# A change to a kernel

A Trainium2 kernel in raw Bass. Each change is traced through the code before it is run; then its result is given, and at the end why.

## The inputs

From the reference program:

~~~python
kernel_name = 'mk_decoder_preln_d2_seqx_r8_b347c3'
~~~

The reference program's inputs, by name, type and shape:

~~~text
x: float32 [16, 128, 256]
ctx_2048: float32 [16, 128, 256]
mask_BxS2_bk0: bool [16, 128]
L0_attn_w_qkv: float32 [768, 256]
L0_attn_b_qkv: float32 [768]
L0_attn_w_o: float32 [256, 256]
L0_attn_b_o: float32 [256]
L0_xattn_ssm_kernel: float32 [16, 256]
L0_xattn_D: float32 [16]
L0_ffn_router_w: float32 [8, 256]
L0_ffn_w1: float32 [8, 256, 256]
L0_ffn_v1: float32 [8, 256, 256]
L0_ffn_w2: float32 [8, 256, 256]
L0_ffn_shared_gate: float32 [256, 256]
L0_ffn_shared_up: float32 [256, 256]
L0_ffn_shared_down: float32 [256, 256]
L1_attn_Wq: float32 [256, 256]
L1_attn_bq: float32 [256]
L1_attn_Wk: float32 [256, 256]
L1_attn_bk: float32 [256]
L1_attn_Wv: float32 [256, 256]
L1_attn_bv: float32 [256]
L1_ffn_w1: float32 [1024, 256]
L1_ffn_b1: float32 [1024]
L1_ffn_ln_g: float32 [1024]
L1_ffn_ln_b: float32 [1024]
L1_ffn_w2: float32 [256, 1024]
L1_ffn_b2: float32 [256]
~~~

## The kernel

This version passes the check below. Parts that the changes do not touch are left out, as marked.

~~~python
from contextlib import ExitStack
import concourse.bass as bass
from concourse import mybir
from concourse.bass import ds
P = 128
NB = 16
D = 256
KT = D // P
NH = 16
HD = D // NH
GR = 4
GH = NH // GR
VW = 32
NE = 8
NI = 256
# ... lines 16 to 18 left out
INNER = 1024
# ... lines 20 to 22 left out
ATT_SCALE = float(HD) ** -0.5
F32 = mybir.dt.float32
# ... lines 25 to 30 left out
AX = mybir.AxisListType
def wait(eng, sem, value):
    if isinstance(value, int) and value <= 0:
        return
    eng.wait_ge(sem, value)
def there(t):
    return not isinstance(t, int) or 0 <= t < NB
# ... lines 38 to 48 left out
def upto(n):
    return min(n, NB) if isinstance(n, int) else n
class Stage:
    def __init__(self, tensor, scalar, vector, gpsimd, x_ready=None, sync=None, summed=None,
                 scattered=None, zeroed=None, pool_zero=None, sync_weights=None, weights=None,
                 beside=None, done=None, mask=None, follow=None, start=None, early=None):
# ... lines 55 to 58 left out
        self.beside, self.done, self.mask, self.follow = beside, done, mask, follow
        self.start, self.early = start, early
def build(nc, a, out, stages=6):
    ctx = ExitStack()
    with ctx:
        def sb(name, cols, dt=F32, rows=P):
            return ctx.enter_context(nc.sbuf_tensor(name, [rows, cols], dt))[:, :]
        def sem(name):
            return ctx.enter_context(nc.semaphore(name))
        x = sb("x", NB * D)
        xnT_all = sb("xnT_all", KT * NB * P)
        xn_all = sb("xn_all", NB * D)
        wide = sb("wide", NB * INNER)
        w_ex = wide[:, 0:KT * NE * 3 * NI]
        outT = wide[:, KT * NE * 3 * NI:]
        ctx_sb = sb("ctx_sb", NB * D)
        ctxT = sb("ctxT", KT * NB * P)
        w_qkv = [sb(f"w_qkv{n}", KT * 3 * D) for n in range(2)]
        w_o = sb("w_o", KT * D)
        w_sh = sb("w_sh", KT * 3 * D)
        WORK = 6144
        work = sb("work", WORK)
        BESIDE = 4672
        beside_xn = work[:, BESIDE:BESIDE + 2 * D]
        ffn_cols = sb("ffn_cols", 32)
        mem_cols = sb("mem_cols", 8 + NB)
        norm_buf = [{"bn": sb(f"bn{k}", 2 * 6), "mv": sb(f"mv{k}", 2 * 2),
                     "var_eps": sb(f"var_eps{k}", 2), "rstd": sb(f"rstd{k}", 2)} for k in range(2)]
# ... lines 87 to 93 stand in the diff
        tick_act = sb("tick_act", 1)
        tick_pool = sb("tick_pool", 2)
        ident = sb("ident", P)
        row_bias = sb("row_bias", 3 * D)
        rw = sb("rw", KT * NE)
        SMALL = 2048
        small = sb("small", SMALL)
        tri = sb("tri", P)
        tri_bf = sb("tri_bf", P, BF16)
        ones_bf = sb("ones_bf", P, BF16)
        slot_iota = sb("slot_iota", NS + NE + NE * NE)
        psum = ctx.enter_context(nc.psum_tensor("ps", [P, 8 * 512], F32))[:, :]
        ps = [psum[:, k * 512:(k + 1) * 512] for k in range(8)]
        kt_x = lambda ap, n: ap.rearrange("p (c n) -> p c n", n=n)
        xnT_all3 = kt_x(xnT_all, NB * P)
        outT3 = kt_x(outT, NB * P)
        ctxT3 = kt_x(ctxT, NB * P)
        ctxR3 = kt_x(xn_all, NB * P)
        w_qkv3 = [kt_x(w, 3 * D) for w in w_qkv]
        w_o3 = kt_x(w_o, D)
        w_sh_gu = kt_x(w_sh[:, 0:KT * 2 * D], 2 * D)
        w_sh_d = kt_x(w_sh[:, KT * 2 * D:], D)
        w_ex_gu = kt_x(w_ex[:, 0:KT * NE * 2 * NI], NE * 2 * NI)
        w_ex_d = kt_x(w_ex[:, KT * NE * 2 * NI:], NE * D)
        rw3 = kt_x(rw, NE)
# ... lines 119 to 138 left out
        front_sem = [{k: sem(f"front{n}_" + k) for k in (
            "bn_done", "stats", "eps_done", "rstd", "xn", "xnT_ps", "xnT")} for n in range(2)]
        class Front:
            def __init__(self, which, tiles_before, x_ready, own_x=False, copies_before=None, xn=xn):
                self.base = tiles_before
                self.base_T = tiles_before if copies_before is None else copies_before
# ... lines 145 to 150 left out
                self.xn, self.xnT_ps, self.xnT = sems["xn"], sems["xnT_ps"], sems["xnT"]
# ... lines 152 to 167 left out
        def front_rstd(pool, f, t, u):
            pool.wait_ge(f.stats, f.base + t + 1)
            pool.tensor_tensor(f.var_eps[u], f.var[u], powers[:, 1:2], ALU.add
                               ).then_inc(f.eps_done, 1)
            pool.wait_ge(f.eps_done, f.base + t + 1)
            pool.tensor_tensor(f.rstd_v[u], f.var_eps[u], powers[:, 0:1], ALU.pow
                               ).then_inc(f.rstd, 1)
# ... lines 175 to 183 left out
        def front_transpose(pe, f, t, u, bank):
            pe.wait_ge(f.xn, f.base + t + 1)
            wait(pe, f.xnT, f.base_T + t)
            for c in range(KT):
                mm = pe.transpose(bank[:, c * P:(c + 1) * P],
                                  f.xn_buf[:, u * D + c * P:u * D + (c + 1) * P], ident)
            mm.then_inc(f.xnT_ps, 1)
        def front_copy(act, f, t, u, bank, free, freed):
            act.wait_ge(f.xnT_ps, f.base + t + 1)
            wait(act, free, freed)
            act.copy(slot2(xnT, u, D), bank[:, 0:D]).then_inc(f.xnT, 1)
        att_sem = {k: sem("att_" + k) for k in (
            "qv_ps", "v_ps", "k_ps", "q_sb", "k_sb", "v_sb", "s_ps", "mx", "sub", "exp", "pT_ps", "pT",
            "pv", "oT", "ot_ps", "rsum", "att", "attT_ps", "attT", "o_ps", "x_bias", "x_new", "ones")}
        def attention(layer, x_ready, before, beside, follow):
            f = Front(0, 2 * NB * layer, x_ready, copies_before=2 * NB * layer)
            s = att_sem
            B = NB * layer
            o = 0
            prob = [work[:, r * 512:(r + 1) * 512] for r in range(GR)]
            o += GR * 512
            qT = [kt_x(work[:, o + u * D:o + (u + 1) * D], P) for u in range(2)]
            o += 2 * D
            va = [work[:, o + u * NH * VW:o + (u + 1) * NH * VW].rearrange("p (h w) -> p h w", w=VW)
                  for u in range(2)]
            o += 2 * NH * VW
            att = work[:, o:o + D]
            o += D
            attT = kt_x(work[:, o:o + D], P)
            o += D
            oT = work[:, o:o + 512]
            o += 512
# ... lines 216 to 236 stand in the diff
                wait(pe, s["pT"], 4 * B + 4 * t + r)
                for h in range(GH):
                    mm = pe.transpose(T[:, h * P:(h + 1) * P], prob[r][:, h * P:(h + 1) * P],
                                      ident)
                mm.then_inc(s["pT_ps"], 1)
            def pe_pv(pe, t, u):
                pe.wait_ge(s["pT"], 4 * B + 4 * (t + 1))
                pe.wait_ge(s["v_sb"], B + t + 1)
                wait(pe, s["att"], B + t)
                for r in range(GR):
                    for k in range(GH):
                        mm = pe.matmul(O[VW * k:VW * k + VW, r * P:(r + 1) * P], va[u][:, GH * r + k, :],
                                       probT[r][:, k * P:(k + 1) * P], start=True, stop=True,
                                       skip_group_check=True)
                mm.then_inc(s["pv"], 1)
            def pe_o_turn(pe, t):
                pe.wait_ge(s["oT"], B + t + 1)
                for r in range(GR):
                    mm = pe.transpose(OT[:, r * P:(r + 1) * P], oT[:, r * P:(r + 1) * P], ident)
                mm.then_inc(s["ot_ps"], 1)
            def pe_q(pe, t, u):
# ... lines 258 to 289 stand in the diff
            def pe_out(pe, t):
                pe.wait_ge(s["attT"], 2 * (t + 1))
                wait(pe, s["x_new"], B + t)
                for c in range(KT):
                    mm = pe.matmul(M[:, 0:D], attT[:, c, :], w_o3[:, c, :], start=(c == 0),
                                   stop=(c == KT - 1), skip_group_check=True)
# ... lines 296 to 339 stand in the diff
            def tensor(pe):
                pe.wait_ge(ident_loaded, 16)
                before(pe)
                front_transpose(pe, f, 0, 0, X)
# ... lines 344 to 350 stand in the diff
            def act_exp(act, t, g):
                act.wait_ge(s["sub"], 2 * B + 2 * t + g + 1)
                act.activation(prob2[g], prob2[g], ACT.Exp, scale=ATT_SCALE).then_inc(s["exp"], 1)
            def act_copy(act, t, r):
                act.wait_ge(s["pT_ps"], 4 * B + 4 * t + r + 1)
                wait(act, s["pv"], B + t)
# ... lines 357 to 370 stand in the diff
                wait(act, s["ot_ps"], B + t)
                act.copy(oT, O).then_inc(s["oT"], 1)
            def act_attT(act, t):
                act.wait_ge(s["attT_ps"], t + 1)
                wait(act, s["o_ps"], t)
                for c in range(KT):
# ... lines 377 to 403 stand in the diff
                before(act)
# ... lines 405 to 432 stand in the diff
                dve.reciprocal(rsum, O3[:, :, HD]).then_inc(s["rsum"], 1)
                dve.wait_ge(s["rsum"], B + t + 1)
                if layer == 0:
                    wait(dve, s["attT_ps"], t)
                else:
                    wait(dve, s["x_new"], B + t)
                dve.tensor_tensor(att.rearrange("p (h w) -> p h w", w=HD), O3[:, :, 0:HD],
                                  rsum.unsqueeze(2).broadcast_to([P, NH, HD]),
                                  ALU.mult).then_inc(s["att"], 1)
            def dve_x(dve, t):
                dve.wait_ge(s["x_bias"], B + t + 1)
                dve.wait_ge(s["o_ps"], t + 1)
                dve.tensor_tensor(tile_of(x, t), tile_of(x, t), M[:, 0:D], ALU.add
                                  ).then_inc(s["x_new"], 1)
            def pool_x(pool, t):
                pool.wait_ge(s["x_bias"], B + t + 1)
                pool.wait_ge(s["att"], B + t + 1)
                pool.tensor_tensor(tick_pool[:, 0:1], powers[:, 0:1], powers[:, 1:2], ALU.add
                                   )
                pool.tensor_tensor(tile_of(x, t), tile_of(x, t), att, ALU.add
                                   ).then_inc(s["x_new"], 1)
            def dve_body(dve, t, u, i):
# ... lines 455 to 475 stand in the diff
                for t in range(2):
                    front_stats(dve, f, t, t)
                    front_xn(dve, f, t, t)
                    beside("dve", dve, t - 2)
                for u in range(2):
                    dve.memset(va[u], 1.0).then_inc(s["ones"], 1)
                dve.wait_ge(cols_loaded, 32)
                dve_keys(dve, 0, 0)
# ... lines 484 to 491 stand in the diff
                        pool.wait_ge(rows_loaded, 16)
# ... lines 493 to 498 stand in the diff
            def gpsimd(pool):
                pool.wait_ge(powers_loaded, 16)
                front_rstd(pool, f, 0, 0)
                front_rstd(pool, f, 1, 1)
                beside("pool", pool, -1)
                pipeline(pool, lambda t, u, i: pool_body(pool, t, u, i), ahead=2, behind=BEHIND, first=6,
                         beside=lambda t: beside("pool", pool, t))
            return Stage(tensor=tensor, scalar=scalar, vector=vector, gpsimd=gpsimd,
                                   x_ready=lambda eng, t: wait(eng, s["x_new"], B + t + 1))
        def convolution(x_ready, before):
            f = Front(1, 0, x_ready, own_x=True, xn=beside_xn)
            s = {k: sem(f"conv_{k}") for k in (
                "toep0", "toep1", "kv", "conv", "prod", "sum")}
            kv = [kt_x(ctxT[:, u * 2048:(u + 1) * 2048], 1024) for u in range(2)]
            toep = [kt_x(small[:, 800 + u * 512:800 + (u + 1) * 512], D) for u in range(2)]
            prod = [ctx_sb[:, u * 1024:(u + 1) * 1024] for u in range(2)]
            def beside(name, eng, t, u, step, X=None, KO=None):
# ... lines 516 to 521 left out
                if name == "pool" and there(n):
                    front_rstd(eng, f, n, 1 - u)
                if name == "pe" and step == 0 and there(m):
                    front_transpose(eng, f, m, u, X)
                if name == "act" and step == 1 and there(m):
                    eng.wait_ge(f.xnT_ps, m + 1)
                    eng.copy(xnT_all3[:, :, ds(m * P, P)], kt_x(X[:, 0:D], P)).then_inc(f.xnT, 1)
                if name == "pe" and step == "X read":
                    wait(eng, f.xnT, upto(t - 3))
# ... lines 531 to 544 left out
            def pe_blocks(pe, u, blocks):
                for o in blocks:
                    lt, half = o // 2, o % 2
                    for c in range(1 - lt, KT):
                        mm = pe.matmul(ps[4 * u + o], toep[u][:, c, lt * P:(lt + 1) * P],
                                       kv[u][:, c, half * 512:(half + 1) * 512],
                                       start=(c == 1 - lt), stop=(c == KT - 1),
                                       skip_group_check=True)
# ... lines 553 to 560 left out
            def tensor(pe):
                before(pe)
                pe.wait_ge(f.xnT, NB)
# ... lines 564 to 576 left out
            def pool_kv(pool, h, u, guard):
                src = ctxR3.rearrange("p c (b n) -> p c b n", n=P)
                for c in range(KT):
                    chan = src[:, c, :, ds(h * CD, CD)]
                    pool.tensor_tensor(
                        kv[u][:, c, :].rearrange("p (b i j) -> p b i j", i=CD, j=CD),
                        chan.unsqueeze(3).broadcast_to([P, NB, CD, CD]),
                        chan.unsqueeze(2).broadcast_to([P, NB, CD, CD]),
# ... lines 585 to 594 left out
            def dve_prod(dve, h, u, lt):
                q = xnT_all3[:, lt, :].rearrange("p (b n) -> p b n", n=P)[:, :, ds(h * CD, CD)]
                both = psum[:, (4 * u + 2 * lt) * 512:(4 * u + 2 * lt + 2) * 512]
                dve.wait_ge(s["sum"], 2 * h + lt + 1)
                dve.wait_ge(s["conv"], 4 * h + 2 * lt + 2)
                dve.tensor_tensor(prod[lt].rearrange("p (b j i) -> p b j i", i=CD, j=CD),
                                  both.rearrange("p (b j i) -> p b j i", i=CD, j=CD),
                                  q.unsqueeze(2).broadcast_to([P, NB, CD, CD]),
                                  ALU.mult).then_inc(s["prod"], 1)
            def dve_sum(dve, h, lt):
                dst = outT3[:, lt, :].rearrange("p (b n) -> p b n", n=P)
                dve.wait_ge(s["prod"], 2 * h + lt + 1)
                dve.tensor_reduce(dst[:, :, ds(h * CD, CD)],
                                  prod[lt].rearrange("p (b j i) -> p b j i", i=CD, j=CD),
                                  AX.X, ALU.add).then_inc(s["sum"], 1)
            def vector(dve):
                dve.wait_ge(f.xnT, f.base_T + NB)
# ... lines 612 to 618 left out
            return Stage(follow=beside, sync=sync, tensor=tensor, scalar=scalar, vector=vector,
                                   gpsimd=gpsimd, summed=s["sum"], early=(pe_early, pool_early))
        def experts(conv_done, beside_slots):
# ... lines 622 to 649 left out
            mx, m2, gate_e, gate, posf = cut(16), cut(16), cut(16), cut(16), cut(16)
# ... lines 651 to 656 left out
            RANK, COUNT, lg = ps[2][:, 0:P], ps[3][:, 0:NE], ps[3][:, 0:NB * NE]
            def act_route(act, t, u, i):
                if there(t - 2):
                    act.wait_ge(f.xnT_ps, f.base + t - 1)
                    act.copy(xnT_all3[:, :, ds((t - 2) * P, P)], kt_x(ps[2][:, 0:D], P)
                             ).then_inc(f.xnT, 1)
            def pe_route(pe, t, u, i):
                if there(t):
                    wait(pe, s["x_conv"], t - 1)
                    for c in range(KT):
                        mm = pe.transpose(ps[u][:, c * P:(c + 1) * P], outT3[:, c, t * P:(t + 1) * P], ident)
                    mm.then_inc(s["o_ps"], 1)
                if there(t - 2):
                    pe.wait_ge(f.xn, f.base + t - 1)
                    wait(pe, f.xnT, f.base_T + t - 2)
                    for c in range(KT):
                        mm = pe.transpose(ps[2][:, c * P:(c + 1) * P],
                                          xn_all[:, (t - 2) * D + c * P:(t - 2) * D + (c + 1) * P], ident)
                    mm.then_inc(f.xnT_ps, 1)
                if there(t - 3):
                    pe.wait_ge(f.xnT, f.base_T + t - 2)
# ... lines 678 to 681 left out
            def dve_route(dve, t, u, i):
                if there(t):
                    dve.wait_ge(s["o_ps"], t + 1)
                    dve.tensor_tensor(tile_of(x, t), tile_of(x, t), ps[u][:, 0:D],
# ... lines 686 to 689 left out
            def pool_route(pool, t, u, i):
                if there(t):
                    front_rstd(pool, f, t, u)
            def dve_positions(dve):
# ... lines 694 to 698 left out
                bc = lambda ap: ap.unsqueeze(2).broadcast_to([P, NB, NE])
                rows = lambda ap, k: ap.unsqueeze(1).broadcast_to([P, k, NE])
                dve.wait_ge(s["lg_ps"], NB)
                step(dve.tensor_reduce(mx, te(lg), AX.X, ALU.max))
                step(dve.tensor_tensor(te(eq), te(lg), bc(mx), ALU.is_equal))
                step(dve.tensor_tensor(te(pr), te(eq), rows(prefer, NB), ALU.mult))
                step(dve.tensor_reduce(m2, te(pr), AX.X, ALU.max))
# ... lines 706 to 710 left out
                step(dve.tensor_tensor(te(slot_prod), rows(slots_of, NE), te(lower), ALU.mult))
                step(dve.tensor_reduce(first_slot, te(slot_prod), AX.X, ALU.add))
                step(dve.tensor_scalar(first_row, first_slot, float(P), None, ALU.mult))
                step(dve.tensor_tensor(te(val), te(RANK), rows(first_row, NB), ALU.add))
                step(dve.tensor_tensor(te(val), te(val), te(onehot), ALU.mult))
                step(dve.tensor_reduce(posf, te(val), AX.X, ALU.add))
                dve.tensor_copy(pos, posf).then_inc(s["pos"], 1)
                step(dve.tensor_tensor(te(cmp), slot_no.unsqueeze(2).broadcast_to([P, NS, NE]),
                                       rows(first_slot, NS), ALU.is_ge))
                step(dve.tensor_reduce(esum, te(cmp), AX.X, ALU.add))
# ... lines 721 to 738 left out
            def pe_half(pe, n, p, kt):
                c, k = p // 2, p % 2
                if kt == 0:
                    pe.wait_ge([s["sh_silu"], s["sh_h"]][k], 2 * n + c + 1)
                    if p == 0:
                        pe.wait_ge(f.xnT, f.base_T + 4 * n + 4)
                mm = pe.matmul(ps[4 + p], w_sh_gu[:, kt, k * D + c * P:k * D + (c + 1) * P],
                               xnT_all3[:, kt, ds(n * 512, 512)],
                               start=(kt == 0), stop=(kt == KT - 1), skip_group_check=True)
# ... lines 748 to 756 left out
            def act_piece(act, n, p):
                if p % 2 == 0:
# ... lines 759 to 761 left out
                    act.activation(sh_silu[c], ps[4 + p], ACT.Silu).then_inc(s["sh_silu"], 1)
            def dve_piece(dve, n, p):
                if p % 2 == 1:
# ... lines 765 to 767 left out
                    dve.tensor_tensor(sh_h[:, ds(n * 1024 + c * 512, 512)], sh_silu[c], ps[4 + p],
# ... lines 769 to 779 left out
            def pe_shared(pe, first, last):
                for n in range(first // 4, last // 4):
                    for j in range(4):
                        pe.wait_ge(s["sh_h"], 2 * n + 4)
                        pe.wait_ge(s["x_shared"], 4 * n + j + 1)
                        for c in range(KT):
                            mm = pe.matmul(ps[j % 2][:, 0:D], sh_h[:, n * 1024 + c * 512 + j * P:n * 1024 + c * 512 + (j + 1) * P],
                                           w_sh_d[:, c, :], start=(c == 0), stop=(c == KT - 1))
                        mm.then_inc(s["sh_y"], 1)
            def dve_shared(dve, first, last):
                with dve.Fori(first // 4, last // 4) as n:
                    for j in range(4):
                        dve.wait_ge(s["sh_y"], 4 * n + j + 1)
                        dve.tensor_tensor(tile_of(x, 4 * n + j), tile_of(x, 4 * n + j), ps[j % 2][:, 0:D],
# ... lines 794 to 815 left out
            def pe_turn_slot(pe, t, u, i):
                pe.wait_ge(s[f"xs{u}"], 16 * (i + 1))
                wait(pe, s["xsT"], t)
                for c in range(KT):
                    mm = pe.transpose(ps[4][:, c * P:(c + 1) * P], xs[u][:, c * P:(c + 1) * P], ident)
                mm.then_inc(s["xsT_ps"], 1)
            def pe_slot(pe, t, u, i):
# ... lines 823 to 829 left out
                if in_range(t - 1):
                    pe.wait_ge(s["h"], t)
                    wait(pe, s["hT"], t - 1)
                    for c in range(KT):
                        mm = pe.transpose(ps[5][:, c * P:(c + 1) * P], h[1 - u][:, c * P:(c + 1) * P], ident)
# ... lines 835 to 853 left out
            def act_turn(act, t, u):
                act.wait_ge(s["xsT_ps"], t + 1)
                wait(act, s["gu"], t - 1)
                act.copy(xsT[u], ps[4][:, 0:D]).then_inc(s["xsT"], 1)
            def act_slot(act, t, u, i):
                if in_range(t + 1):
                    act_turn(act, t + 1, 1 - u)
                if in_range(t - 1):
                    act.wait_ge(s["hT_ps"], t)
                    wait(act, s["y_ps"], t - 2)
                    act.copy(hT[1 - u], ps[5][:, 0:D]).then_inc(s["hT"], 1)
                if in_range(t):
                    act.wait_ge(s["gu"], t + 1)
                    wait(act, s["h"], t - 1)
                    act.activation(silu[u], ps[u][:, 0:NI], ACT.Silu).then_inc(s["silu"], 1)
            def dve_slot(dve, t, u, i):
                if in_range(t):
                    dve.wait_ge(s["silu"], t + 1)
                    wait(dve, s["hT_ps"], t - 1)
                    dve.tensor_tensor(h[u], silu[u], ps[2 + u][:, 0:NI], ALU.mult).then_inc(s["h"], 1)
                if in_range(t - 1):
# ... lines 875 to 877 left out
                    dve.tensor_copy(y[1 - u], ps[6 + 1 - u][:, 0:D]).then_inc(s["y"], 1)
# ... lines 879 to 882 left out
            def pool_zero(pool):
                pool.memset(zeros, 0.0).then_inc(s["zero"], 1)
                pool.wait_ge(s["zero"], 1)
                pool.dma_start(sorted_x.rearrange("(s p) d -> p s d", p=P),
                               zeros.unsqueeze(1).broadcast_to([P, NS, D])).then_inc(s["zeroed"], 16)
# ... lines 888 to 942 left out
            def scalar(act):
                act.wait_ge(conv_done, 2 + 2 * CH)
                act.copy(tick_act, powers[:, 1:2]).then_inc(s["sh_silu"], 2)
# ... lines 946 to 948 left out
                act.activation(gate_e, mx, ACT.Exp, scale=-1.0).then_inc(s["gate_exp"], 1)
# ... lines 950 to 985 left out
        def memory_attention(x_ready):
# ... lines 987 to 992 left out
            bias = xnT_all[:, 2048:4096]
# ... lines 994 to 1006 left out
            def mask(dve, t):
                if t == 0:
                    dve.wait_ge(s["mask_loaded"], 16)
                    dve.tensor_scalar(bias, mask8, -1.0, NEG, ALU.add, ALU.mult).then_inc(s["mask"], 1)
# ... lines 1011 to 1013 left out
            def on_pe(pe, t, u, step, X, KO):
# ... lines 1015 to 1022 left out
                if step == 1 and there(m):
                    pe.wait_ge(f.xnT, f.base_T + m + 1)
                    wait(pe, s["masked"], m)
                    wait(pe, s["x_new"], t - 4)
                    for c in range(KT):
                        mm = pe.matmul(KO[:, D:D + P], xnT2[:, (1 - u) * D + c * P:(1 - u) * D + (c + 1) * P],
                                       ctxT3[:, c, ds(m * P, P)], start=(c == 0), stop=(c == KT - 1),
                                       skip_group_check=True)
                    mm.then_inc(s["s_ps"], 1)
                if step == 3 and there(p):
                    pe.wait_ge(s["pT"], p + 1)
                    wait(pe, s["masked"], upto(t - 2))
                    wait(pe, s["x_new"], p)
                    pe.matmul(KO[:, D:2 * D], probT[u], tile_of(ctx_sb, p), start=True, stop=True,
                              skip_group_check=True).then_inc(s["r_ps"], 1)
                if step == "X read":
                    wait(pe, f.xnT, f.base_T + upto(t - 2))
                    wait(pe, s["pT"], upto(t - 3))
            def on_act(act, t, u, step, X):
                m, p = t - 3, t - 4
                if step == 1:
                    if there(p):
                        act.wait_ge(s["pT_ps"], p + 1)
                    if there(m):
                        act.wait_ge(f.xnT_ps, f.base + m + 1)
                        wait(act, s["s_ps"], m - 1)
                        act.copy(slot2(xnT2, 1 - u, D), X[:, 0:D]).then_inc(f.xnT, 1)
                    if there(p):
                        wait(act, s["r_ps"], p - 1)
                        act.copy(probT[u], X[:, D:D + P]).then_inc(s["pT"], 1)
# ... lines 1053 to 1058 left out
            def on_dve(dve, t, u, step, KO):
# ... lines 1060 to 1067 left out
                if step == 2 and there(m):
                    dve.wait_ge(s["s_ps"], m + 1)
# ... lines 1070 to 1101 left out
        def feed_forward(x_ready, before):
# ... lines 1103 to 1114 left out
            rows = xn_all[:, 0:3 * INNER]
# ... lines 1116 to 1123 left out
            qT = [work[:, 3072 + u * 512:3072 + (u + 1) * 512].bitcast(BF16) for u in range(2)]
# ... lines 1125 to 1131 left out
            def sync(sp):
                sp.wait_ge(s["w_done"], 2)
                sp.dma_start(rows, a["ffn_rows"].partition_broadcast(P)).then_inc(s["rows_loaded"], 16)
# ... lines 1135 to 1149 left out
            def pe_weights(pe, t):
                if t == 2:
# ... lines 1152 to 1154 left out
                    pe.matmul(ps[7][:, D:D + 2], ones, wabs, start=True, stop=True).then_inc(s["w_tot"], 1)
# ... lines 1156 to 1211 left out
            def pool_unscale(pool, t, u, k, read):
                wait(pool, *read)
# ... lines 1214 to 1223 left out
            def act_first(act, t, u, i):
                if there(t + 1):
                    act_squares(act, t + 1, 1 - u)
                if there(t - 2):
# ... lines 1228 to 1230 left out
                    act.copy(tick_act, c_eps)
# ... lines 1232 to 1234 left out
                if there(t):
                    act.wait_ge(s["qT_ps"], t + 1)
                    wait(act, s["h_ps"], 2 * (t - 1))
                    act.activation(qT[u][:, 0:D], TB[u][:, 0:D], ACT.Identity, bias=c_nmagic
                                   ).then_inc(s["qT"], 1)
            def pe_first(pe, t, u, i):
                if there(t):
                    pe.wait_ge(s["rounded"], t + 1)
                    wait(pe, s["qT"], t - 1)
# ... lines 1244 to 1247 left out
                if there(t - 1):
# ... lines 1249 to 1253 left out
                    pe.wait_ge(s["qT"], t)
                    for j in range(2):
                        for c in range(KT):
                            mm = pe.matmul(HB[1 - u][j], qT[1 - u][:, c * P:(c + 1) * P],
# ... lines 1258 to 1260 left out
            def dve_abs(dve, t, u):
                dve.wait_ge(f.xn, f.base + t + 1)
                wait(dve, s["largest"], t - 1)
                dve.tensor_reduce(absmax[u], slot2(xn, u, D), AX.X, ALU.max,
# ... lines 1265 to 1283 left out
            def pool_first(pool, t, u, i):
                if there(t):
                    pool_factors(pool, t, u, 0)
                if there(t + 2):
                    front_rstd(pool, f, t + 2, u)
# ... lines 1289 to 1295 left out
            TB2 = [[ps[0], ps[7]], [ps[5], ps[6]]]
            Y = [ps[1], ps[2]]
# ... lines 1298 to 1300 left out
            def act_var(act, t, u):
                act.activation(junk, Ht(t), ACT.Square, scale=INNER ** -0.5, bias=nmean32[u],
                               accum_out=var[u]).then_inc(s["var"], 1)
            def act_int(act, t, u, half):
                act.activation(qT[u][:, half * 512:(half + 1) * 512], TB2[u][half], ACT.Identity,
                               bias=c_nmagic).then_inc(s["qT"], 1)
            def act_second(act, t, u, i):
# ... lines 1308 to 1313 left out
                if there(t + 1):
                    act.copy(tick_act, c_eps)
# ... lines 1316 to 1323 left out
                if there(t):
# ... lines 1325 to 1327 left out
                    act.copy(tick_act, c_eps)
                    act.activation(junk, Ht(t), ACT.Square, scale=INNER ** -0.5, accum_out=ms[u]
                                   ).then_inc(s["squares"], 1)
            def pe_second(pe, t, u, i):
                if there(t - 2):
                    pe.wait_ge(s["qT"], NB + 2 * (t - 1))
                    wait(pe, s["x_new"], t - 3)
                    for c in range(8):
                        mm = pe.matmul(Y[u][:, 0:D], qT[u][:, c * P:(c + 1) * P], wq[1][:, c, :],
                                       start=(c == 0), stop=(c == 7))
                    mm.then_inc(s["y_ps"], 1)
                if there(t - 1):
                    pe.wait_ge(s["rounded"], NB + t)
                    wait(pe, s["qT"], NB + 2 * (t - 2))
# ... lines 1342 to 1345 left out
            def dve_second(dve, t, u, i):
# ... lines 1347 to 1366 left out
                if there(t):
# ... lines 1368 to 1370 left out
                    dve.tensor_reduce(absmax[u], Ht(t), AX.X, ALU.max, apply_absolute_value=True
# ... lines 1372 to 1421 left out
            def start(name, eng, t):
# ... lines 1423 to 1428 left out
                if name == "pool" and t == NB:
                    front_rstd(eng, f, 0, 0)
# ... lines 1431 to 1436 left out
                if name == "pool" and t == NB + 1:
                    front_rstd(eng, f, 1, 1)
# ... lines 1439 to 1451 left out
        def sync_loads(sp):
# ... lines 1453 to 1458 left out
            sp.dma_start(w_qkv3[0], cp(a["w_qkv0"])).then_inc(attn_loaded[0], 16)
            for dst, src in ((qk_cols, a["bias_cols"]), (of_head, a["of_head"])):
# ... lines 1461 to 1463 left out
            sp.dma_start(w_o3, cp(a["w_o"])).then_inc(w_o_loaded, 16)
# ... lines 1465 to 1472 left out
            sp.dma_start(w_qkv3[1], cp(a["w_qkv1"])).then_inc(attn_loaded[1], 16)
# ... lines 1474 to 1493 left out
        nothing = lambda eng: None
# ... lines 1495 to 1502 left out
        attn0 = attention(0, x0_ready, nothing, first_stores, lambda *v, **k: conv.follow(*v, **k))
# ... lines 1504 to 1518 left out
        attn1 = attention(1, moe.x_ready, slots_and_context, around, lambda *v, **k: memory.follow(*v, **k))
# ... lines 1520 to 1523 left out
        def _(sp):
# ... lines 1525 to 1528 left out
            result = kt_x(outT if stages == 2 else x, D)
# ... lines 1530 to 1553 left out
        def _(dve):
            dve.memset(tick_act, 0.0).then_inc(tick_made, 1)
            for stage in every:
                stage.vector(dve)
        @block.tensor
        def _(pe):
            for stage in every:
                stage.tensor(pe)
def layouts(v):
    import numpy as np
    f = {k: np.asarray(w) for k, w in v.items()}
    cols = lambda b: b.reshape(-1, P).T
# ... lines 1566 to 1577 stand in the diff
        "shared_gu": np.concatenate([f["L0_ffn_shared_gate"].T, f["L0_ffn_shared_up"].T], 1),
        "shared_d": f["L0_ffn_shared_down"].T,
        "expert_gu": np.concatenate([f["L0_ffn_w1"], f["L0_ffn_v1"]], 2).transpose(1, 0, 2).reshape(D, -1),
        "expert_d": f["L0_ffn_w2"].transpose(1, 0, 2).reshape(NI, -1),
        "mask": f["mask_BxS2_bk0"].reshape(1, -1).view(np.int32),
        "ffn_w1": f["L1_ffn_w1"].T, "ffn_w2": f["L1_ffn_w2"].T,
# ... lines 1584 to 1590 stand in the diff
    }
    return {k: np.ascontiguousarray(w) for k, w in m.items()}
def kernel(**inputs):
    import numpy as np
    import concourse.bacc as bacc
    from concourse.bass_utils import run_bass_kernel_spmd
    nc = bacc.Bacc("TRN2", target_bir_lowering=False, num_devices=1)
    arrays = layouts(inputs)
    a = {k: nc.dram_tensor("in_" + k, w.shape, mybir.dt.from_np(w.dtype), kind="ExternalInput").ap()
         for k, w in arrays.items()}
    out = nc.dram_tensor("out_x", (NB, P, D), F32, kind="ExternalOutput").ap()
    build(nc, a, out)
    r = run_bass_kernel_spmd(nc, [{"in_" + k: w for k, w in arrays.items()}], core_ids=[0])
    return r.results[0]["out_x"]
~~~

## The check

Each version is built for the chip and then run in the instruction-level simulator with its race detector on. The run must end, and the outputs must be finite and agree with the reference within bounds. A version can fail by a data race, a semaphore race, a deadlock, NaN or inf, wrong values, a read of memory that it has not written, or a refusal by the build. The simulator fills memory that was never written with NaN and refuses most reads of bytes that still belong to an earlier tile.

## Change 1, to the kernel above

~~~diff
--- before.py
+++ after.py
@@ -87,7 +87,7 @@
         xn = sb("xn", 2 * D)
         xnT = sb("xnT", 2 * D)
         qk_cols = sb("qk_cols", 2 * 6)
-        of_head = sb("of_head", GH)
+        of_head = sb("of_head", 2)
         powers = sb("powers", 7)
         tick = sb("tick", 1)
         ticks = sb("ticks", 4)
@@ -216,21 +216,27 @@
             mxs = work[:, o:o + 4 * GR]
             rsum = work[:, o + 16:o + 32]
             assert o + 32 <= BESIDE
-            kTm = [kt_x(outT[:, u * 1024:(u + 1) * 1024], 512) for u in range(2)]
+            kTm = [kt_x(outT[:, u * 1024:u * 1024 + 512], 2 * P) for u in range(2)]
             probT = [outT[:, 2048 + r * 512:2048 + (r + 1) * 512] for r in range(GR)]
-            S, T, O, M, X, QV, K = ps[0:2], ps[2], ps[3], ps[4], ps[5], ps[6], ps[7]
+            S, T, O, M, X = ps[0:4], ps[4], ps[5], ps[6], ps[7]
+            Q, K, V = S[0], S[1], S[2]
             OT = O
-            S2 = psum[:, 0:1024].rearrange("p (h k) -> p h k", k=P)
+            S2 = [psum[:, g * 1024:(g + 1) * 1024].rearrange("p (h k) -> p h k", k=P) for g in range(2)]
             prob2 = [work[:, g * 1024:(g + 1) * 1024] for g in range(2)]
             O3 = OT.rearrange("p (h w) -> p h w", w=VW)
             bias = qk_cols[:, 6 * layer:6 * layer + 6]
             BEHIND = 5
             w = w_qkv3[layer]
-            def pe_scores(pe, t, u, g):
-                wait(pe, s["sub"], 2 * B + 2 * t + g)
-                for k in range(2):
-                    rows = slice(64 * k, 64 * k + 64)
-                    mm = pe.matmul(S[k], qT[u][rows, g, :], kTm[u][rows, g, :], start=True, stop=True)
+            def pe_scores(pe, t, u):
+                pe.wait_ge(s["q_sb"], 2 * B + 2 * (t + 1))
+                pe.wait_ge(s["k_sb"], 2 * B + 2 * (t + 1))
+                pe.wait_ge(s["v_sb"], B + t + 1)
+                wait(pe, s["sub"], 2 * B + 2 * t)
+                for c in range(KT):
+                    for i in range(GR):
+                        rows = slice(32 * i, 32 * i + 32)
+                        mm = pe.matmul(S[i][:, c * 2 * P:(c + 1) * 2 * P], qT[u][rows, c, :],
+                                       kTm[u][rows, c, :], start=True, stop=True, skip_group_check=True)
                 mm.then_inc(s["s_ps"], 1)
             def pe_turn(pe, t, u, r):
                 pe.wait_ge(s["exp"], 2 * B + 2 * t + r // 2 + 1)
@@ -258,32 +264,33 @@
                 xT = lambda c: xnT[:, u * D + c * P:u * D + (c + 1) * P]
                 pe.wait_ge(f.xnT, f.base_T + t + 1)
                 wait(pe, s["q_sb"], 2 * B + 2 * t)
-                wait(pe, s["v_sb"], B + t)
+                wait(pe, s["sub"], 2 * B + 2 * t - 1)
                 for j in range(2):
                     for c in range(KT):
-                        mm = pe.matmul(QV[:, j * P:(j + 1) * P], w[:, c, j * P:(j + 1) * P], xT(c),
+                        mm = pe.matmul(Q[:, j * P:(j + 1) * P], w[:, c, j * P:(j + 1) * P], xT(c),
                                   start=(c == 0), stop=(c == KT - 1), skip_group_check=True)
                 mm.then_inc(s["qv_ps"], 1)
-            def pe_v(pe, t, u):
-                xT = lambda c: xnT[:, u * D + c * P:u * D + (c + 1) * P]
-                pe.wait_ge(s["q_sb"], 2 * B + 2 * (t + 1))
-                for c in range(KT):
-                    mm = pe.matmul(QV[:, D:2 * D], xT(c), w[:, c, 2 * D:3 * D], start=(c == 0),
-                                   stop=(c == KT - 1), skip_group_check=True)
-                mm.then_inc(s["v_ps"], 1)
             def pe_k(pe, t, u):
                 xT = lambda c: xnT[:, u * D + c * P:u * D + (c + 1) * P]
                 wait(pe, s["k_sb"], 2 * B + 2 * t)
+                wait(pe, s["sub"], 2 * B + 2 * t - 1)
                 for j in range(2):
                     for c in range(KT):
                         mm = pe.matmul(K[:, j * P:(j + 1) * P], w[:, c, D + j * P:D + (j + 1) * P],
                                        xT(c), start=(c == 0), stop=(c == KT - 1),
                                        skip_group_check=True)
                 mm.then_inc(s["k_ps"], 1)
-            def pe_att_turn(pe, t, xnT_before):
+            def pe_v(pe, t, u):
+                xT = lambda c: xnT[:, u * D + c * P:u * D + (c + 1) * P]
+                wait(pe, s["v_sb"], B + t)
+                wait(pe, s["sub"], 2 * B + 2 * t)
+                for c in range(KT):
+                    mm = pe.matmul(V[:, 0:D], xT(c), w[:, c, 2 * D:3 * D], start=(c == 0),
+                                   stop=(c == KT - 1), skip_group_check=True)
+                mm.then_inc(s["v_ps"], 1)
+            def pe_att_turn(pe, t):
                 pe.wait_ge(s["att"], B + t + 1)
                 wait(pe, s["attT"], 2 * t)
-                wait(pe, f.xnT, f.base_T + xnT_before)
                 for c in range(KT):
                     mm = pe.transpose(X[:, D + c * P:D + (c + 1) * P], att[:, c * P:(c + 1) * P], ident)
                 mm.then_inc(s["attT_ps"], 1)
@@ -296,44 +303,45 @@
                 mm.then_inc(s["o_ps"], 1)
             def pe_body(pe, t, u, i):
                 if there(t):
-                    pe.wait_ge(s["q_sb"], 2 * B + 2 * (t + 1))
-                    pe.wait_ge(s["k_sb"], 2 * B + 2 * (t + 1))
-                    pe_scores(pe, t, u, 0)
-                if there(t + 1):
-                    pe_q(pe, t + 1, 1 - u)
+                    pe_scores(pe, t, u)
                 if there(t - 1):
                     pe_turn(pe, t - 1, 1 - u, 2)
-                wait(pe, f.xnT, f.base_T + upto(t + 2))
                 if layer == 0:
-                    wait(pe, s["attT"], 2 * upto(t - 2))
-                follow("pe", pe, t, u, 0, X=X, KO=M)
-                if there(t + 1):
-                    pe_k(pe, t + 1, 1 - u)
+                    follow("pe", pe, t - 1, 1 - u, "X read")
+                    if there(t + 1):
+                        wait(pe, s["attT"], 2 * (t - 2))
+                        front_transpose(pe, f, t + 1, 1 - u, X)
+                    if there(t - 2):
+                        pe_att_turn(pe, t - 2)
+                else:
+                    wait(pe, f.xnT, f.base_T + upto(t + 1))
+                    follow("pe", pe, t, u, 0, X=X, KO=M)
                 if there(t - 1):
                     pe_turn(pe, t - 1, 1 - u, 3)
-                if layer == 0 and there(t - 2):
-                    follow("pe", pe, t, u, "X read")
-                    pe_att_turn(pe, t - 2, upto(t + 2))
-                follow("pe", pe, t, u, 1, X=X, KO=M)
-                if there(t):
-                    pe_scores(pe, t, u, 1)
-                if there(t - 1):
-                    pe_pv(pe, t - 1, 1 - u)
-                if there(t + 1):
-                    pe_v(pe, t + 1, 1 - u)
-                if there(t):
-                    pe_turn(pe, t, u, 0)
-                if there(t + 2):
-                    if layer == 0:
-                        wait(pe, s["attT"], 2 * (t - 1))
-                    follow("pe", pe, t, u, "X read")
-                    front_transpose(pe, f, t + 2, u, X)
-                if there(t - 1):
-                    pe_o_turn(pe, t - 1)
                 if layer == 0 and there(t - 2):
                     if isinstance(t, int) and t == 2:
                         pe.wait_ge(w_o_loaded, 16)
                     pe_out(pe, t - 2)
+                if layer == 1:
+                    follow("pe", pe, t, u, 1, X=X, KO=M)
+                    if there(t + 1):
+                        follow("pe", pe, t, u, "X read")
+                        front_transpose(pe, f, t + 1, 1 - u, X)
+                if there(t - 1):
+                    pe_pv(pe, t - 1, 1 - u)
+                if there(t + 1):
+                    pe_q(pe, t + 1, 1 - u)
+                    pe_k(pe, t + 1, 1 - u)
+                if there(t):
+                    pe_turn(pe, t, u, 0)
+                if there(t - 1):
+                    pe_o_turn(pe, t - 1)
+                if there(t + 1):
+                    pe_v(pe, t + 1, 1 - u)
+                if layer == 0:
+                    wait(pe, s["attT"], 2 * upto(t - 1))
+                    wait(pe, f.xnT, f.base_T + upto(t + 2))
+                    follow("pe", pe, t, u, 0, X=X, KO=M)
                 if there(t):
                     pe_turn(pe, t, u, 1)
                 follow("pe", pe, t, u, 3, X=X, KO=M)
@@ -344,7 +352,6 @@
                 pe.wait_ge(attn_loaded[layer], 16)
                 pe_q(pe, 0, 0)
                 pe_k(pe, 0, 0)
-                front_transpose(pe, f, 1, 1, X)
                 pe_v(pe, 0, 0)
                 pipeline(pe, lambda t, u, i: pe_body(pe, t, u, i), ahead=2, behind=BEHIND, first=6,
                          beside=lambda t: beside("pe", pe, t))
@@ -357,14 +364,14 @@
                 act.copy(probT[r], T).then_inc(s["pT"], 1)
             def act_q(act, t, u):
                 act.wait_ge(s["qv_ps"], B + t + 1)
-                wait(act, s["s_ps"], 2 * B + 2 * (t - 1))
+                wait(act, s["s_ps"], B + t - 1)
                 for c in range(KT):
-                    act.activation(qT[u][:, c, :], QV[:, c * P:(c + 1) * P], ACT.Identity,
+                    act.activation(qT[u][:, c, :], Q[:, c * P:(c + 1) * P], ACT.Identity,
                                    bias=bias[:, c:c + 1]).then_inc(s["q_sb"], 1)
             def act_v(act, t, u):
                 act.wait_ge(s["v_ps"], B + t + 1)
                 wait(act, s["pv"], B + t - 1)
-                act.copy(va[u][:, :, 0:HD], QV[:, D:2 * D].rearrange("p (h w) -> p h w", w=HD)
+                act.copy(va[u][:, :, 0:HD], V[:, 0:D].rearrange("p (h w) -> p h w", w=HD)
                          ).then_inc(s["v_sb"], 1)
             def act_oT(act, t):
                 act.wait_ge(s["pv"], B + t + 1)
@@ -377,27 +384,35 @@
                     act.activation(attT[:, c, :], X[:, D + c * P:D + (c + 1) * P], ACT.Identity,
                                    bias=bias[:, 4 + c:5 + c]).then_inc(s["attT"], 1)
             def act_body(act, t, u, i):
-                if there(t + 1):
-                    act_q(act, t + 1, 1 - u)
                 if there(t - 1):
                     act_copy(act, t - 1, 2)
-                follow("act", act, t, u, 1, X=X)
+                if layer == 0:
+                    if there(t - 2):
+                        act.wait_ge(s["attT_ps"], t - 1)
+                    if there(t + 1):
+                        front_copy(act, f, t + 1, 1 - u, X, s["v_ps"], B + t)
+                    if there(t - 2):
+                        act_attT(act, t - 2)
+                else:
+                    follow("act", act, t, u, 1, X=X)
                 if there(t - 1):
                     act_copy(act, t - 1, 3)
+                if layer == 1 and there(t + 1):
+                    front_copy(act, f, t + 1, 1 - u, X, s["v_ps"], B + t)
                 if there(t):
                     act_exp(act, t, 0)
-                if layer == 0 and there(t - 2):
-                    act_attT(act, t - 2)
                 if there(t - 1):
                     act_oT(act, t - 1)
                 if there(t + 1):
+                    act_q(act, t + 1, 1 - u)
+                if there(t):
+                    act_exp(act, t, 1)
+                    act_copy(act, t, 0)
+                if there(t + 1):
                     act_v(act, t + 1, 1 - u)
-                if there(t):
-                    act_copy(act, t, 0)
-                if there(t + 2):
-                    front_copy(act, f, t + 2, u, X, s["v_ps"], B + t + 1)
-                if there(t):
-                    act_exp(act, t, 1)
+                if layer == 0:
+                    follow("act", act, t, u, 1, X=X)
+                if there(t):
                     act_copy(act, t, 1)
                 follow("act", act, t, u, 3, X=X)
             def scalar(act):
@@ -405,28 +420,27 @@
                 front_copy(act, f, 0, 0, X, s["v_ps"], B)
                 act.wait_ge(cols_loaded, 32)
                 act_q(act, 0, 0)
-                front_copy(act, f, 1, 1, X, s["v_ps"], B)
                 act.wait_ge(s["ones"], 2 * layer + 2)
                 act_v(act, 0, 0)
                 pipeline(act, lambda t, u, i: act_body(act, t, u, i), ahead=2, behind=BEHIND, first=6,
                          beside=lambda t: beside("act", act, t))
             def dve_softmax(dve, t, g):
                 m = mxs[:, 8 * g:8 * g + 8]
-                dve.wait_ge(s["s_ps"], 2 * B + 2 * t + g + 1)
-                dve.tensor_reduce(m, S2, AX.X, ALU.max).then_inc(s["mx"], 1)
+                dve.wait_ge(s["s_ps"], B + t + 1)
+                dve.tensor_reduce(m, S2[g], AX.X, ALU.max).then_inc(s["mx"], 1)
                 dve.wait_ge(s["mx"], 2 * B + 2 * t + g + 1)
                 wait(dve, s["pT_ps"], 4 * B + 4 * (t - 1) + 2 * g + 2)
-                dve.tensor_tensor(prob2[g].rearrange("p (h k) -> p h k", k=P), S2,
+                dve.tensor_tensor(prob2[g].rearrange("p (h k) -> p h k", k=P), S2[g],
                                   m.unsqueeze(2).broadcast_to([P, 2 * GH, P]),
                                   ALU.subtract).then_inc(s["sub"], 1)
             def dve_keys(dve, t, u):
                 dve.wait_ge(s["k_ps"], B + t + 1)
-                wait(dve, s["s_ps"], 2 * B + 2 * (t - 1))
+                wait(dve, s["s_ps"], B + t - 1)
                 for c in range(KT):
                     dve.scalar_tensor_tensor(
                         kTm[u][:, c, :].rearrange("p (e k) -> p e k", k=P),
-                        K[:, c * P:(c + 1) * P].unsqueeze(1).broadcast_to([P, GH, P]),
-                        bias[:, 2 + c:3 + c], of_head.unsqueeze(2).broadcast_to([P, GH, P]),
+                        K[:, c * P:(c + 1) * P].unsqueeze(1).broadcast_to([P, 2, P]),
+                        bias[:, 2 + c:3 + c], of_head.unsqueeze(2).broadcast_to([P, 2, P]),
                         ALU.add, ALU.mult).then_inc(s["k_sb"], 1)
             def dve_att(dve, t):
                 dve.wait_ge(s["ot_ps"], B + t + 1)
@@ -455,21 +469,20 @@
                 follow("dve", dve, t, u, 0, KO=M)
                 if there(t):
                     dve_softmax(dve, t, 0)
-                if layer == 0 and there(t - 3):
-                    dve_x(dve, t - 3)
+                    dve_softmax(dve, t, 1)
                 if there(t + 2):
                     front_stats(dve, f, t + 2, u)
                 if there(t + 1):
                     dve_keys(dve, t + 1, 1 - u)
+                follow("dve", dve, t, u, 1, KO=M)
+                if layer == 0 and there(t - 2):
+                    dve_x(dve, t - 2)
+                if there(t - 1):
+                    dve_att(dve, t - 1)
+                follow("dve", dve, t, u, 2, KO=M)
                 if there(t + 2):
                     front_xn(dve, f, t + 2, u)
-                follow("dve", dve, t, u, 2, KO=M)
-                follow("dve", dve, t, u, 1, KO=M)
-                if there(t):
-                    dve_softmax(dve, t, 1)
                 follow("dve", dve, t, u, "2 end", KO=M)
-                if there(t - 1):
-                    dve_att(dve, t - 1)
                 follow("dve", dve, t, u, 3, KO=M)
             def vector(dve):
                 before(dve)
@@ -484,8 +497,6 @@
                 pipeline(dve, lambda t, u, i: dve_body(dve, t, u, i), ahead=2, behind=BEHIND, first=6,
                          beside=lambda t: beside("dve", dve, t))
             def pool_body(pool, t, u, i):
-                if there(t + 2):
-                    front_rstd(pool, f, t + 2, u)
                 if there(t):
                     pool.wait_ge(f.xn, f.base + t + 1)
                     if isinstance(t, int) and t == 0:
@@ -493,6 +504,8 @@
                     pool.tensor_tensor(tile_of(x, t), tile_of(x, t),
                                        row_bias[:, layer * D:(layer + 1) * D],
                                        ALU.add).then_inc(s["x_bias"], 1)
+                if there(t + 2):
+                    front_rstd(pool, f, t + 2, u)
                 follow("pool", pool, t, u, 0)
                 if layer == 1 and there(t - 1):
                     pool_x(pool, t - 1)
@@ -1566,12 +1579,16 @@
     ctx = f["ctx_2048"]
     ctx_t = ctx.reshape(NB * P, D).T
     eye = np.eye(P, dtype=np.float32)
+    at = np.arange(D)
+    head = at % P // 32 * GH + at // P * 2 + at % 32 // HD
+    order = head * HD + at % HD
+    turn = lambda w, n: np.concatenate([w[..., k * D:(k + 1) * D][..., order] for k in range(n)] + [w[..., n * D:]], -1)
     m = {
         "x": f["x"], "ctx": ctx, "ctx_t": ctx_t, "ctx_rev_t": ctx_t[::-1],
-        "w_qkv0": f["L0_attn_w_qkv"].T, "w_o": f["L0_attn_w_o"].T,
-        "w_qkv1": np.concatenate([f["L1_attn_Wq"], f["L1_attn_Wk"], f["L1_attn_Wv"]], 1),
-        "bias_cols": np.concatenate([cols(f["L0_attn_b_qkv"]), cols(f["L1_attn_bq"]),
-                                     cols(f["L1_attn_bk"]), cols(f["L1_attn_bv"])], 1),
+        "w_qkv0": turn(f["L0_attn_w_qkv"].T, 2), "w_o": f["L0_attn_w_o"].T,
+        "w_qkv1": turn(np.concatenate([f["L1_attn_Wq"], f["L1_attn_Wk"], f["L1_attn_Wv"]], 1), 2),
+        "bias_cols": np.concatenate([cols(turn(f["L0_attn_b_qkv"], 2)), cols(turn(f["L1_attn_bq"], 1)),
+                                     cols(turn(f["L1_attn_bk"], 1)), cols(f["L1_attn_bv"])], 1),
         "row_bias": np.concatenate([f["L0_attn_b_o"], f["L1_attn_bv"], f["L1_ffn_b2"]]),
         "ssm": f["L0_xattn_ssm_kernel"], "ssm_d": f["L0_xattn_D"].reshape(-1, 1),
         "router": f["L0_ffn_router_w"].T,
@@ -1584,7 +1601,7 @@
         "ffn_rows": np.concatenate([f["L1_ffn_b1"], f["L1_ffn_ln_g"], f["L1_ffn_ln_b"]]),
         "ident": eye,
         "tri": np.triu(np.ones((P, P), np.float32), 1),
-        "of_head": np.stack([(np.arange(P) // HD) % GH == e for e in range(GH)], 1).astype(np.float32),
+        "of_head": np.stack([(np.arange(P) // HD) % 2 == e for e in range(2)], 1).astype(np.float32),
         "powers": np.tile(np.float32([-0.5, EPS, 127, MAGIC, -MAGIC, 1 / INNER, -INNER ** -0.5]), (P, 1)),
         "slot_iota": np.tile(np.concatenate([np.arange(NS), NE - np.arange(NE),
                                              np.tril(np.ones((NE, NE)), -1).ravel()]), (P, 1)).astype(np.float32),
~~~

### Trace

1. Hunks in order.
 - `of_head` shrinks from 4 columns to 2.
 - `kTm` becomes 2 chunks of 256 columns. Banks move: S = 0..3, T = 4, O = 5, M = 6, X = 7, with Q, K, V on S[0], S[1], S[2]. `S2` becomes two pairs of banks.
 - `pe_scores` makes eight K=32 matmuls and one `s_ps` per tile.
 - `pe_q`, `pe_k`, `pe_v` get waits on `sub`. `pe_att_turn` loses its `xnT` wait.
 - `pe_body`, `act_body`, `dve_body` are reordered. The front transpose and copy run one tile ahead, `dve_x` two behind.
 - Preambles lose tile 1's transpose and copy. `dve_softmax`, `dve_keys`, `act_q` recount `s_ps`. Pool does `x_bias` before `front_rstd`.
 - `layouts` permutes Q and K columns and biases, and remakes `of_head`.

2. Do heads land where `prob[r]` and `va` expect them? Position at = 128c + 32i + 16e + d gets head 4i + 2c + e. Bank S[i] column (2c+e)·128 therefore holds head 4i + (2c+e). `pe_pv` pairs `va[u][:, GH*r+k]` with `probT[r]` block k, which is head 4r+k. These agree. `turn(..., 2)` permutes Q and K of the 768-column weights and leaves V. For layer 1's biases `turn(..., 1)` leaves an empty tail, and `bias_cols` still has 12 columns. The mask `(p // 16) % 2 == e` keeps one head inside each 32 rows. The permutation is the same for Q and K, so the dot product holds.

3. Shapes and legality. `kTm[u][:, c, :]` is 256 columns, split (e k) as 2×128. K is broadcast to [P,2,P] and `of_head` to [P,2,P]. K is the only PSUM tensor input. Each score output is 256 fp32 within one bank, at offset 0 or 256. `S2[g]` covers 1024 columns, as before.

4. Row tiles: can two of them write one bank together? Row tile i writes only S[i], and c=0 and c=1 in S[i] use the same tile. The neighbouring Q, K, V products used banks 0, 1, 2, and scores first wait for `q_sb` 2(t+1), `k_sb` 2(t+1), `v_sb` t+1, so those writes have ended. Each start clears bits of a bank where no other group is open. MATMULs complete in order, so the one `s_ps` on the last covers all eight.

5. Bank reuse of S. `pe_q(t+1)` and `pe_k(t+1)` wait `sub` ≥ 2B+2t+1, the g=0 subtraction of tile t, which releases banks 0 and 1. `pe_v(t+1)` waits 2B+2t+2, releasing bank 2. Bank 3 is released by scores' own wait on `sub` 2B+2(t+1). For t=0 in layer 0 these values are ≤0 and skipped; in layer 1 they are 31 and 32, reached by layer 0. ACT reading Q (bank 0) beside DVE reading K (bank 1) is two banks.

6. SBUF double buffers. `act_q(t)` and `dve_keys(t)` wait `s_ps` ≥ B+t-1, meaning scores of t-2 ended; this matches one increment per tile. `front_copy(t+1)` waits `v_ps` ≥ B+t, so v(t-1), the last reader of that slot after q and k, has ended. `prob2[1]` waits `pT_ps` 4B+4t, which is turn (t-1,3).

7. X, layer 0. PE body t: X read with t-1, wait `attT` 2(t-2), transpose t+1, `pe_att_turn(t-2)`. Could ACT read bank 7 during the second write? ACT waits `attT_ps` ≥ t-1 before `front_copy`, so both writes ended. The later `follow` 0 waits `attT` 2·upto(t-1) and `xnT` upto(t+2), hence both reads. Its ACT copy is released by next body's X read, upto((t)-3). The definition of m is left out; parity u and that count fit m=t-4. At t=15 there is no front copy and `pe_att_turn(13)` waits `attT` 26 itself; at t=17 the wait is 32, with tile 15 done.

8. X, layer 1. `follow` 0 waits `xnT` upto(t+1), tile t copied. ACT step 1 waits both `pT_ps` and `xnT_ps` before copying. X read waits `xnT` m+1 and `pT` p+1, then PE transposes t+1. For t≥15 X read is not called, but step 1 waits `xnT` m+1 and step 3 waits `pT` p+1 before the next body.

9. Cycle hunt, layer 0, body 6. DVE softmax(6,1) needs turn(5,3); PE reaches it after transposing 7 (xn from DVE body 5) and `att_turn(4)` (att from body 5), with ACT copy(5,2) first in its body. PE out(4) needs ACT attT(4), which follows front_copy(7). pv(5) needs copy(5,3). q(7) needs `sub` 13. v(7) needs `sub` 14, already free. ACT copy(6,0) needs turn(6,0), which precedes v. DVE keys(7) needs k(7). Nothing returns. Body 0: scores(0) needs the preamble's q, k, v, then transpose(1) needs xn(1), from the DVE preamble.

10. Cycle hunt, layer 1. PE `follow` 1 now stands before `pe_k(t+1)`, and DVE step 1 and 2 stand after `dve_keys(t+1)`. Does PE step 1 need them? It waits `masked` m, made by body t-1's mask, and memory `x_new` t-4. Were that made in DVE step 1 of body t, there would be a cycle. But the passing order had DVE step 2, which waits `s_ps` m+1 from PE step 1, ahead of DVE step 1; that placement would have hung already. So `x_new` t-4 comes from step 0 or the previous body. ACT step 1 waits only PE products. No cycle in the printed lines.

11. Swapping DVE steps 1 and 2: the bodies of step 1 are left out for both followers, so their mutual order cannot be checked.

12. M and O. `pe_out(t-2)` waits `x_new` B+t-2, tile t-3 added by DVE body t-1. `dve_x(t-2)` waits `o_ps` t-1. O keeps `att`, `oT`, `ot_ps`.

13. Stage borders. Convolution's PE waits `xnT` NB, implying every `x_new` and earlier ACT and DVE read. Attention 1's first transpose waits xn, which follows the experts' DVE reads of banks 6 and 7; ACT's silu reads feed those. `pe_early` is left out.

14. `pe_weights` writes `ps[7][:, D:D+2]` at t==2. Bank 7 was K and is now X. Its caller and the reader are left out. If it ran beside attention 1, columns D onward of X are first written there at t=4 (p=0), so two columns read promptly survive; the waits around it are unseen. This remains a risk without a printed fault.

15. Pool: `x_bias(t)` waits xn(t), then rstd(t+2) waits stats(t+2), which DVE issues after the softmaxes; DVE xn(t+2) comes later. `dve_x(t-2)` needs `x_bias` t-1, long done.

16. Weighing: every printed count, bank and permutation closes. The riskiest new access is V and Q/K living in the score banks, closed by the `sub` waits in `pe_q`, `pe_k` and `pe_v` and the `q_sb`, `k_sb` and `v_sb` waits in `pe_scores`. Residual risk sits in bank 7's hidden user and the swapped steps. The forecast is that it passes.

Verdict before the run: it passes the check (chance of passing: 75 in 100).

### Result

The version passed the check. It also gave the right result on a Trainium2 chip.

## Why change 1 passed

A near version failed with a data race:

~~~text
PsumBankConflict: PSUM bank conflict (core 0): Activation READ(ps) and the earlier PE WRITE(ps) both use PSUM bank 7, partitions 0-31, and nothing orders them: the earlier instruction is PE instruction #112 and engine Activation is only synchronized with PE instructions through #110.
Prior Instruction I-4949 :  PE Matmult out=[dt.float32@ps_set+3968:[[4096, 128], [1, 128]]] in=[dt.float32@ident_set:[[128, 128], [1, 128]], dt.float32@work_set+3712:[[6144, 128], [1, 128]]] start_tensor_calc=True stop_tensor_calc=True is_transpose=True tile_size=(128, 128) tile_position=(0, 0)  update:S[att_attT_ps]++1
[cut]
~~~

From that version to this one:

~~~diff
--- before.py
+++ after.py
@@ -388,4 +388,6 @@
                     act_copy(act, t - 1, 2)
                 if layer == 0:
+                    if there(t - 2):
+                        act.wait_ge(s["attT_ps"], t - 1)
                     if there(t + 1):
                         front_copy(act, f, t + 1, 1 - u, X, s["v_ps"], B + t)
~~~

The new order puts two PE writers in bank 7 ahead of one ACT turn. `front_transpose(pe, f, t + 1, 1 - u, X)` fills X columns 0 to 255, then `pe_att_turn(pe, t - 2)` fills columns 256 to 511. ACT then runs `front_copy` before `act_attT`. `front_copy` by itself waits on `f.xnT_ps`, which the first transpose group raises, and on `s["v_ps"]` ≥ B+t, which `pe_v` of tile t-1 raised before this body; neither covers `pe_att_turn(pe, t - 2)`. The line that keeps this right is `act.wait_ge(s["attT_ps"], t - 1)`, placed before `front_copy`: the count t-1 means that the attention transposes of tile t-2 have ended.

The near version lacks exactly that line. Its message names an ACT read of bank 7 against PE instruction #112, with ACT synchronized only through #110. The output offset 3968 is 7·512 + 384, and the input `work_set+3712` is `att` at 3584 plus 128. So #112 is the second transpose of `pe_att_turn`, the one that increments `att_attT_ps`. The ACT instruction is not printed; it is likely the read in `front_copy`.

Disjoint columns do not help. The rule is the Trainium skill's PSUM page: two engines in one bank and quadrant at once collide, whatever the address. The message reports the same conflict.

The trace in hindsight. The forecast was right. Step 7 decided it: it put both PE writes before the ACT read and closed the pair with the `attT_ps` ≥ t-1 wait, the line the near version lacks. The last step instead ranked V, Q and K in the score banks as riskiest; steps 4 and 5 close that.

Steps 7, 10, 11, 13 and 14 rested partly on left-out lines: the follower's m in step 7, the `masked` producer in 10, both followers' DVE steps in 11, the experts' border in 13 and the caller of `pe_weights` in 14. The pass settles the doubts of steps 11 and 14 for this version in the simulator. The chip run shows a right result only.

To carry over. When a reorder lets PE write two parts of one PSUM bank before another engine reads the first part, check that the reader waits for the last of those writes, not only for the one whose data it takes.
